# A change to a kernel

A Trainium2 kernel in raw Bass. Each change is traced through the code before it is run; then its result is given, and at the end why.

## The inputs

From the reference program:

~~~python
kernel_name = 'mk_prb_d2_jaxref_r8_f5b2c4'
~~~

The reference program's inputs, by name, type and shape:

~~~text
L0_attn_x: float32 [16, 256, 128]
L0_attn_Wq: float32 [128, 128]
L0_attn_Wk: float32 [128, 128]
L0_attn_Wv: float32 [128, 128]
L0_attn_Wo: float32 [128, 128]
L0_ffn_Wg: float32 [128, 8]
L0_ffn_bg: float32 [8]
L0_ffn_W1: float32 [8, 128, 512]
L0_ffn_b1: float32 [8, 512]
L0_ffn_W2: float32 [8, 512, 128]
L0_ffn_b2: float32 [8, 128]
L1_attn_w_qkv: float32 [128, 384]
L1_attn_w_proj: float32 [128, 128]
L1_attn_b_proj: float32 [128]
L1_ffn_W_r: float32 [128, 128]
L1_ffn_W_k: float32 [128, 128]
L1_ffn_W_v: float32 [128, 128]
L1_ffn_mu_r: float32 [128]
L1_ffn_mu_k: float32 [128]
~~~

## The kernel

This version passes the check below. Parts that the changes do not touch are left out, as marked.

~~~python
import functools
from contextlib import ExitStack
import numpy as np
import concourse.bass as bass
from concourse import mybir
P = 128
D = 128
H, DH = 16, 8
B, T = 16, 256
TOK = B * T
NT = TOK // P
GT = 4
NG = NT // GT
NE, HID, TOPK = 8, 512, 2
# ... lines 15 to 53 left out
def build(nc, x_in, Wq, Wk, Wv, Wo, Wg, bg, W1, b1, W2, b2, w_qkv, w_proj, b_proj, W_r, W_k, W_v,
# ... lines 55 to 57 left out
    ALU, ACT, AX = mybir.AluOpType, mybir.ActivationFunctionType, mybir.AxisListType
    ds = bass.ds
    st = ExitStack()
    def sbuf(name, shape, dt=f32):
        return st.enter_context(nc.sbuf_tensor(name, shape, dt))
    def sem(name):
        return st.enter_context(nc.semaphore(name))
# ... lines 65 to 67 left out
    def const(name):
        lo, hi = CONSTS[name]
        return cst[:, lo:hi]
    def passing(name):
        lo, hi = CONSTS[name]
        return cq[:, lo - NKEPT:hi - NKEPT]
    ident = const("ident")
# ... lines 75 to 79 left out
    NQ = 3 * D + NE
    DA = D + H
    NW = 2 * D + DA
    qkv = sbuf("qkv", [P, NT * NW])
    qkv3 = qkv[:, :].rearrange("p (n c) -> p n c", c=NW)
# ... lines 85 to 90 left out
    w_in = sbuf("w_in", [P, NQ])
# ... lines 92 to 136 left out
    E9 = DH + 1
    HED = H * E9 * DH
    outer = [sbuf(f"outer{n}", [P, HED])[:, :] for n in range(2)]
    high = [sbuf(f"high{n}", [P, HED], f32r)[:, :] for n in range(3)]
    low = [sbuf(f"low{n}", [P, HED], f32r)[:, :] for n in range(3)]
    def kept(r, p):
        return 2 if r else p
# ... lines 144 to 151 stand in the diff
        return b[:, lo * NT * NE:(lo + n) * NT * NE]
    chosen = phi_all[:, 0:TOPK * (NT + 1) * NE // 2].bitcast(bf16).rearrange("p (k a e) -> p k a e", k=TOPK, e=NE)
    oh = chosen[:, :, 1:, :]
    lg, eqs = (routing(outer[1], n, 1).rearrange("p (a e) -> p a e", e=NE) for n in (2, 3))
    masked, behind = (routing(cq, n, 1).rearrange("p (a e) -> p a e", e=NE) for n in (0, 1))
    prod = routing(cq, 2, 2).rearrange("p (k a e) -> p k a e", k=TOPK, e=NE)
# ... lines 158 to 164 left out
    in_outer = [outer[0].bitcast(f16)[:, n * NSP * N8:(n + 1) * NSP * N8] for n in range(NHOT + 1)]
# ... lines 166 to 173 left out
    rden = sbuf("rden", [P, 2 * H])[:, :].rearrange("p (t h) -> p t h", t=2)
    def row(n):
        return r32[:, n, :]
    late = sbuf("late", [P, 2 * D + 2 * P + 2 * H * E9])
# ... lines 178 to 183 stand in the diff
    gate_of_all = yT0[:, 0:NT * NE].rearrange("p (a e) -> p a e", e=NE)
    ps_all = st.enter_context(nc.psum_tensor("banks", [P, 8 * 512], f32))
    ps = [ps_all[:, n * 512:(n + 1) * 512] for n in range(8)]
# ... lines 187 to 206 left out
    rope_ready, rot_ready, rot_last, exp_part, phi_parts, phi_ready = (
        sem("rope_ready"), sem("rot_ready"), sem("rot_last"), sem("exp_part"), sem("phi_parts"), sem("phi_ready"))
    xg_in = [sem(f"xg_in{n}") for n in range(NX)]
    w1_in = [sem(f"w1_in{n}") for n in range(NX)]
    w2_in = sem("w2_in")
    xgT_ps, xgT_ready, up_ps, gelu_ready = sem("xgT_ps"), sem("xgT_ready"), sem("up_ps"), sem("gelu_ready")
# ... lines 213 to 223 stand in the diff
        return not isinstance(g, int) or g >= n
    def till(g, n):
        return not isinstance(g, int) or g <= n
# ... lines 227 to 234 left out
    def deviation(pool, layer, g, n):
        pool.wait_ge(ln_mv[layer], g + 1)
        step = 3 * g - (layer == 0 and g > 0)
        nc.gpsimd.tensor_tensor(ve[n][:, :], mv[n][:, :, 1], eps4[:, :], ALU.add).then_inc(deviation_step[layer], 1)
# ... lines 239 to 243 left out
        nc.gpsimd.tensor_tensor(minus[n][:, :], mv[n][:, :, 0], rstd[n][:, :], ALU.mult).then_inc(deviation_step[layer], 1)
        pool.wait_ge(deviation_step[layer], step + 3)
        nc.gpsimd.tensor_tensor(shift[n][:, :], zero4[:, :], minus[n][:, :], ALU.subtract).then_inc(rstd_ready[layer], 1)
# ... lines 247 to 260 left out
    def normalise_first(v):
        v.wait_ge(deviation_step[0], 2)
        for k in range(GT):
            nc.vector.tensor_scalar(xn[0][:, k, :], x_sb[:, k, :], mv[0][:, k, 0:1], rstd[0][:, k:k + 1],
                                    ALU.subtract, ALU.mult).then_inc(xn_ready[0], 1)
    def keep_warm(n, bank=2):
        for _ in range(n):
            nc.tensor.matmul(ps[bank], zeros_bf[:, :], zeros_bf[:, :].unsqueeze(1).broadcast_to([P, 4, P]),
                             start=True, stop=True)
    def xT_first(pe):
        for h in range(2):
            for t in range(2):
                pe.wait_ge(xn_ready[0], 2 * h + t + 1)
                last = nc.tensor.transpose(ps[h][:, t * P:(t + 1) * P], xn[0][:, 2 * h + t, :], ident)
            last.then_inc(xT_ps, 1)
            keep_warm(1)
    def xT_tensor(pe, g, p):
        pe.wait_ge(xn_ready[0], g + GT)
        pe.wait_ge(xT_ready, max(g, 2))
        for k in range(GT):
            last = nc.tensor.transpose(ps[p][:, k * P:(k + 1) * P], xn[g % NB][:, k, :], ident)
# ... lines 282 to 286 left out
    def values1_half(pe, g, h, p):
# ... lines 288 to 290 left out
        for t in range(2):
            last = nc.tensor.matmul(ps[6 + h][:, t * NV:(t + 1) * NV], xT[p][:, 2 * h + t, :], w_in[:, 2 * D:NQ],
# ... lines 293 to 296 left out
    def queries1_tensor(pe, g, h, p):
        if g * 2 + h >= 3:
            pe.wait_ge(rope_ready, g * 2 + h - 2)
        for t in range(2):
            last = nc.tensor.matmul(qk_bank(g, h)[:, t * 2 * D:(t + 1) * 2 * D], xT[p][:, 2 * h + t, :], w_in[:, 0:2 * D],
# ... lines 302 to 308 left out
    def xT_scalar(act, g, p):
# ... lines 310 to 312 left out
        nc.scalar.copy(xT[p][:, :, :].rearrange("p a b -> p (a b)"), ps[p]).then_inc(xT_ready, 1)
# ... lines 314 to 332 left out
    def place_biases(act):
        act.wait_ge(bias_rows, 16 * 18)
        nc.scalar.copy(bias[:, :], bias_raw).then_inc(bias_ready, 1)
# ... lines 336 to 347 left out
    def rope_sum_vector(v, g, f):
        v.wait_ge(rope_ready, g * 2 + 2)
        a, b = rope_terms(g, f)
        nc.vector.tensor_tensor(a, a, b, ALU.add).then_inc(rot_last, 1)
    def exp_relu(act, g):
        if g in BY_VECTOR:
            act.wait_ge(rot_last, 2 * BY_VECTOR.index(g) + 2)
        else:
            act.wait_ge(rot_ready, g + 1)
        nc.scalar.activation(qk_exp[:, ds(g * GT, GT), :], qkv3[:, ds(g * GT, GT), 0:2 * D], ACT.Exp).then_inc(exp_part, 1)
# ... lines 358 to 377 left out
    def turns_tensor(pe):
        pe.wait_ge(turn_key, 1)
        pe.wait_ge(v_raw, NG * 2)
        nc.tensor.matmul(ps[6][:, 0:NSP], ones_r[:, :].bitcast(f32), by_turn[:, 0, :], start=True, stop=True
# ... lines 382 to 387 left out
    READY_AT = (20, 25)
    SUMS_AT = tuple(1 + i * 33 // 16 + 2 * sum(i > n for n in READY_AT) for i in range(NT + 2))
# ... lines 390 to 398 left out
    def gather_y(pool, g, n):
        k, i = n // GT, g * GT + n % GT
        if n == 0:
            for m in range(NX):
                pool.wait_ge(ye_out[m], 16 * len(range(m, slots_till(g), NX)))
            pool.wait_ge(phi_ready, 2 * (g + 1))
# ... lines 405 to 413 left out
    def store(sp, base, s, at):
        j, n = slot(base, s), s % NX
        sp.wait_ge(ye_ready, j + 1)
        sp.dma_start(y_dram.rearrange("(s r) d -> s r d", r=P)[ds(at, 1), :, :].rearrange("a r d -> r (a d)"), ye[n][:, :]
# ... lines 418 to 425 left out
    def xg_transpose(pe, base, s):
# ... lines 427 to 430 left out
        batches = sum(at + 2 < j for at in Y_STEP)
        if batches:
            pe.wait_ge(yT_ready, batches)
        nc.tensor.transpose(ps[6][:, 0:P], xg[n][:, :], ident).then_inc(xgT_ps, 1)
    SLOT_BANKS = (4, 7, 3)
    def slot_bank(j):
        return ps[SLOT_BANKS[j % 3]]
    def up(pe, base, s):
# ... lines 439 to 443 left out
        for c in range(NC):
            last = nc.tensor.matmul(slot_bank(j)[:, c * P:(c + 1) * P], w1[n][:, c * P:(c + 1) * P], xgT[p][:, :],
                                    start=True, stop=True)
        last.then_inc(up_ps, 1)
    def down(pe, base, s, e):
        j, p = slot(base, s), s % 2
# ... lines 450 to 455 stand in the diff
                                    start=(c == 0), stop=(c == NC - 1))
        last.then_inc(down_ps, 1)
    def xgT_copy(act, base, s):
# ... lines 459 to 462 left out
        nc.scalar.copy(xgT[p][:, :], ps[6][:, 0:P]).then_inc(xgT_ready, 1)
    def gelu(act, base, s, e):
# ... lines 465 to 468 left out
        for c in range(NC):
            last = nc.scalar.activation(hidT[p][:, c, :], slot_bank(j)[:, c * P:(c + 1) * P], ACT.Gelu_apprx_tanh,
                                        bias=b1T[:, ds(e * NC + c, 1)])
        last.then_inc(gelu_ready, 1)
# ... lines 473 to 478 stand in the diff
    def some(base, s):
        return not isinstance(base, int) or 0 <= base + s < NS
# ... lines 481 to 509 left out
    def phi(v, b, p):
        v.wait_ge(phi_parts, b // 2 + 1)
        nc.vector.scalar_tensor_tensor(out=phib[p][:, :, :], in0=qk_exp[:, ds(b * 2, 2), :], scalar=1.0,
                                       in1=qkv3[:, ds(b * 2, 2), 0:2 * D], op0=ALU.min, op1=ALU.add).then_inc(phi_ready, 1)
    def outer_of(r):
        return outer[r].rearrange("p (e h d) -> p e h d", e=E9, d=DH)
    def attn_keys(act, b, r, p):
        act.wait_ge(phi_ready, b + 1)
# ... lines 518 to 525 stand in the diff
        k = phib[p][:, r, D:2 * D].rearrange("p (h d) -> p h d", d=DH)
        vv = qkv3[:, b * 2 + r, 2 * D:3 * D].rearrange("p (e h) -> p e h", h=H)
# ... lines 528 to 535 stand in the diff
                                k.unsqueeze(1).broadcast_to([P, DH, H, DH]),
                                vv.unsqueeze(3).broadcast_to([P, DH, H, DH]), ALU.mult).then_inc(outer_ready, 1)
    def attn_high(act, b, r, p):
        i = b * 2 + r
# ... lines 540 to 579 stand in the diff
        v.wait_ge(cum_ps, i + 1)
# ... lines 581 to 596 stand in the diff
    def attn_divide(v, b):
        v.wait_ge(rden_ready, b + 1)
        if from_(b, 1):
            v.wait_ge(yT_ps, b)
        nc.vector.scalar_tensor_tensor(out=y_tok.rearrange("p (t h e) -> p t h e", t=2, e=DH),
                                       in0=rden.unsqueeze(3).broadcast_to([P, 2, H, DH]), scalar=1.0 / EPS_DEN,
                                       in1=sums[:, :, :, 0:DH], op0=ALU.min, op1=ALU.mult).then_inc(y_ready, 1)
    def attn_transpose(pe, b):
# ... lines 605 to 607 left out
        if b % 2 == 0:
            nc.tensor.transpose(ps[6][:, 3 * P:4 * P], gate_row[:, b * NGR:(b + 2) * NGR], ident)
        for t in range(2):
            last = nc.tensor.transpose(ps[6][:, P + t * P:P + (t + 1) * P], y_tok[:, t * P:(t + 1) * P], ident)
        last.then_inc(yT_ps, 1)
    def attn_yT(act, b):
# ... lines 614 to 616 left out
        if b % 2 == 0:
            nc.scalar.copy(gT[:, :], ps[6][:, 3 * P:4 * P])
        nc.scalar.copy(yT0, ps[6][:, P:3 * P]).then_inc(yT_ready, 1)
    def attn_tokens_bank(pe):
        nc.tensor.matmul(ps[5][:, 0:2 * D], zeros_bf[:, :], zeros_bf[:, :].unsqueeze(1).broadcast_to([P, 2, P]),
                         start=True, stop=False, skip_group_check=True).then_inc(tokens_bank, 1)
    def attn_tokens(act, b):
# ... lines 624 to 627 left out
        nc.scalar.copy(ps[5][:, 0:2 * D].rearrange("p (t c) -> p t c", t=2), x_sb[:, 2 * b:2 * b + 2, :]
                       ).then_inc(tokens_put, 1)
    def attn_project(pe, b):
# ... lines 631 to 637 left out
        cols = slice(b % 2 * 2 * D, (b % 2 + 1) * 2 * D)
        nc.tensor.matmul(ps[5][:, 0:2 * D], gT[:, :], bias[:, cols], start=False, stop=True,
                         skip_group_check=True).then_inc(o_ps, 1)
    def attn_x(act, b):
        act.wait_ge(o_ps, b + 1)
        nc.scalar.copy(x_sb[:, 2 * b:2 * b + 2, :], ps[5][:, 0:2 * D].rearrange("p (t c) -> p t c", t=2)
                       ).then_inc(x_attn, 1)
    Y_STEP = [SUMS_AT[2 * b + 2] + 1 for b in range(B)]
    def steps(eng, expert_step, even, odd, first=None, second=None, third=None, last=None):
        for j in range(-2, SUMS_AT[-1] + 2):
            if first and j == SUMS_AT[0] - 2:
                first()
            between = None
            if j == SUMS_AT[0] - 2:
                between = second
            elif j == SUMS_AT[0] - 1:
                between = third
            elif j in SUMS_AT:
                between = functools.partial(even, SUMS_AT.index(j))
            elif j - 1 in SUMS_AT:
                between = functools.partial(odd, SUMS_AT.index(j - 1))
            elif last and j == SUMS_AT[NT] - 1:
                between = last
            expert_step(eng, 0, j, between=between, batch=Y_STEP.index(j) if j in Y_STEP else None)
    at = [0]
    def view(n):
        at[0] += n
        return qkv[:, at[0] - n:at[0]]
# ... lines 666 to 671 left out
    v_aug = view(GT * DA).rearrange("p (n c) -> p n c", c=DA)
    kvm = view(2 * DA).rearrange("p (b c) -> p b c", c=DA)
    rcp = view(GT * H).rearrange("p (n h) -> p n h", h=H)
# ... lines 675 to 678 left out
    res = [outer[p][:, 0:GP] for p in range(2)]
    assert at[0] <= NT * NW
    kv_bank = ps_all[:, 2 * 512:4 * 512].rearrange("p (n c) -> p n c", c=2 * D)
    nd_bank = ps_all[:, 6 * 512:8 * 512].rearrange("p (n c) -> p n c", c=256)
    y_in = [sem(f"y_in{g}") for g in range(NG)]
    x1_part, x1_tile = sem("x1_part"), sem("x1_tile")
    xT2_ps, xT2_ready, mu_x, mixed = sem("xT2_ps"), sem("xT2_ready"), sem("mu_x"), sem("mixed")
    q_ps, kv_ps, r_ps, kf_ps = sem("q_ps"), sem("kv_ps"), sem("r_ps"), sem("kf_ps")
# ... lines 687 to 693 stand in the diff
    out_done = [sem("out_done0"), sem("out_done1")]
    y1_half, yT1_half_ps, yT1_half, pr_half, res_half = (
        sem("y1_half"), sem("yT1_half_ps"), sem("yT1_half"), sem("pr_half"), sem("res_half"))
# ... lines 697 to 699 left out
    def combine(v, g, lo=0, hi=GT):
        def part(n, k):
            i = g * GT + n
            return nc.vector.scalar_tensor_tensor(out=x_sb[:, i, :], in0=y_moe[:, i, k, :], scalar=sel[k][:, i:i + 1],
                                                  in1=x_sb[:, i, :], op0=ALU.mult, op1=ALU.add)
# ... lines 705 to 715 left out
    def xT2_transpose(pe, g):
# ... lines 717 to 719 left out
        else:
            pe.wait_ge(cq_ready, NT)
        if from_(g, 3):
            pe.wait_ge(yT1_ready, g - 2)
        for n in range(GT):
            last = nc.tensor.transpose(ps[1][:, n * P:(n + 1) * P], xn[g % NB][:, n, :], ident)
# ... lines 726 to 728 left out
    def xT2_copy(act, g, p):
# ... lines 730 to 733 left out
        nc.scalar.copy(xT2_of(p)[:, :, 1:T + 1], ps[1].rearrange("p (b t) -> p b t", t=T)).then_inc(xT2_ready, 1)
# ... lines 735 to 742 left out
    def mix(v, g, p):
        v.wait_ge(mu_x, g + 1)
        for m in range(2):
            t = mix_t[p][m].rearrange("p (b t) -> p b t", t=T)
            last = nc.vector.scalar_tensor_tensor(out=t, in0=xT2_of(p)[:, :, 0:T], scalar=one_mu[:, m:m + 1],
                                                  in1=t, op0=ALU.mult, op1=ALU.add)
        last.then_inc(mixed, 1)
# ... lines 750 to 756 stand in the diff
        v.wait_ge(qparts, g + 1)
        if from_(g, 1):
            v.wait_ge(nd_ps, g)
        nc.vector.scalar_tensor_tensor(out=phi_q, in0=e_q, scalar=1.0, in1=r_q, op0=ALU.min, op1=ALU.add
                                       ).then_inc(phiq_ready, 1)
    def square_keys(v, g):
        v.wait_ge(relu_ready, g + 1)
        if from_(g, 1):
# ... lines 765 to 771 stand in the diff
                                const("head_mask").unsqueeze(1).broadcast_to([P, 2, DA]), ALU.mult
                                ).then_inc(KV_ready, 1)
    def divide(v, g):
        v.wait_ge(nd_ps, g + 1)
        nc.vector.reciprocal(rcp, nd_bank[:, :, D:DA]).then_inc(rcp_ready, 1)
        v.wait_ge(rcp_ready, g + 1)
        if from_(g, 1):
            v.wait_ge(yT1_ps, g)
        nc.vector.tensor_tensor(y1.rearrange("p (n h d) -> p n h d", h=H, d=DH),
                                nd_bank[:, :, 0:D].rearrange("p n (h d) -> p n h d", d=DH),
                                rcp.unsqueeze(3).broadcast_to([P, GT, H, DH]), ALU.mult).then_inc(y1_ready, 1)
    def ffn(v, g, p):
# ... lines 784 to 787 left out
        nc.vector.scalar_tensor_tensor(out=res[p], in0=tanh_r, scalar=1.0, in1=ps[5], op0=ALU.add, op1=ALU.mult
                                       ).then_inc(ffn_ready, 1)
    def add_x1(pool, g, p):
        pool.wait_ge(ffn_ready, g + 1)
        nc.gpsimd.tensor_tensor(res[p], res[p], x1_of(g), ALU.add).then_inc(rest_ready, 1)
    def finish(v, g, p):
        v.wait_ge(rest_ready, g + 1)
        v.wait_ge(pr_ps, g + 1)
        nc.vector.tensor_tensor(res[p], ps[4], res[p], ALU.add).then_inc(res_ready, 1)
    def k_scalar(act, g):
# ... lines 798 to 804 stand in the diff
    def q_scalar(act, g):
        act.wait_ge(q_ps, g + 1)
        if from_(g, 1):
# ... lines 808 to 810 left out
    def yT1_copy(act, g):
# ... lines 812 to 814 left out
        nc.scalar.copy(yT1, ps[1]).then_inc(yT1_ready, 1)
# ... lines 816 to 824 left out
        nc.scalar.activation(tanh_r, ps[4], ACT.Tanh, scale=0.5).then_inc(tanh_ready, 1)
    def kv_tensor(pe, g, p):
# ... lines 827 to 829 left out
        else:
            pe.wait_ge(ye_ready, NS - 2)
            pe.wait_ge(cq_ready, NT)
# ... lines 833 to 836 left out
    def q_tensor(pe, g, p):
        if from_(g, 1):
            pe.wait_ge(y1_ready, g)
# ... lines 840 to 843 left out
    def y1_transpose(pe, g):
        pe.wait_ge(y1_ready, g + 1)
        pe.wait_ge(xT2_ready, min(g + 3, NG) if isinstance(g, int) else g + 3)
        for n in range(GT):
            last = nc.tensor.transpose(ps[1][:, n * P:(n + 1) * P], y1[:, n * P:(n + 1) * P], ident)
# ... lines 849 to 861 left out
    def keys_tensor(pe, g, p):
        if from_(g, 1):
            pe.wait_ge(ffn_ready, g)
        else:
            pe.wait_ge(x_attn, B)
        nc.tensor.matmul(ps[5], wT[:, 2, :], mix_t[p][1], start=True, stop=True).then_inc(kf_ps, 1)
    def project2_tensor(pe, g):
        pe.wait_ge(yT1_ready, g + 1)
        pe.wait_ge(tanh_ready, min(g + 2, NG) if isinstance(g, int) else g + 2)
        nc.tensor.matmul(ps[4], ones_r[:, :], bias[:, BIASP:NBIAS].unsqueeze(1).broadcast_to([P, GT, D]),
# ... lines 872 to 874 left out
                                    start=False, stop=(n == GT - 1), skip_group_check=True)
        last.then_inc(pr_ps, 1)
    def KV_tensor(pe, g):
# ... lines 878 to 884 stand in the diff
                last = nc.tensor.matmul(ps[0][:, b * 256:b * 256 + DA], phi_k[:, n * D:(n + 1) * D],
                                        v_aug[:, n, :], start=(r == 0), stop=(r == 1))
        last.then_inc(KV_ps, 1)
    def values_tensor(pe, g):
        pe.wait_ge(kact_ready, g + 1)
        for n in range(GT):
            last = nc.tensor.matmul(ps[5][:, n * P:(n + 1) * P], k_act[:, n * P:(n + 1) * P], wT[:, 3, :],
# ... lines 892 to 898 stand in the diff
        for n in range(GT):
            last = nc.tensor.matmul(nd_bank[:, n, 0:DA], phi_q[:, n * P:(n + 1) * P], kvm[:, n // 2, :],
                                    start=True, stop=True)
        last.then_inc(nd_ps, 1)
    AHEAD2 = 3
    def group_tensor(pe, g, p):
# ... lines 905 to 908 left out
        if g and till(g, NG - 2):
# ... lines 910 to 922 left out
    def last_tensor(pe):
# ... lines 924 to 933 left out
        for h in range(2):
            pe.wait_ge(y1_half, h + 1)
            for n in range(h * HALF, (h + 1) * HALF):
                last = nc.tensor.transpose(ps[2 * h + 1][:, n * P:(n + 1) * P], y1[:, n * P:(n + 1) * P], ident)
            last.then_inc(yT1_half_ps, 1)
        project2_tensor(pe, g - 1)
        for h in range(2):
            nc.tensor.matmul(out_half(h), ones_r[:, :], bias[:, BIASP:NBIAS].unsqueeze(1).broadcast_to([P, HALF, D]),
# ... lines 942 to 949 left out
    def last_scalar(act):
# ... lines 951 to 957 left out
        for h in range(2):
            act.wait_ge(yT1_half_ps, h + 1)
            nc.scalar.copy(yT1_last[:, h * HALF * P:(h + 1) * HALF * P], ps[2 * h + 1][:, h * HALF * P:(h + 1) * HALF * P]
                           ).then_inc(yT1_half, 1)
    def last_vector(v):
# ... lines 963 to 967 left out
        v.wait_ge(nd_ps, g + 1)
        nc.vector.reciprocal(rcp, nd_bank[:, :, D:DA]).then_inc(rcp_ready, 1)
        v.wait_ge(rcp_ready, g + 1)
        v.wait_ge(yT1_ps, g)
        for h in range(2):
            tiles = slice(h * HALF, (h + 1) * HALF)
            nc.vector.tensor_tensor(y1[:, h * HALF * P:(h + 1) * HALF * P].rearrange("p (n h d) -> p n h d", h=H, d=DH),
                                    nd_bank[:, tiles, 0:D].rearrange("p n (h d) -> p n h d", d=DH),
# ... lines 976 to 979 left out
        nc.vector.tensor_tensor(res[p], res[p], x1_of(g), ALU.add).then_inc(rest_last, 1)
        finish(v, g - 1, 1 - p)
        v.wait_ge(rest_last, 1)
        for h in range(2):
            half = res[p][:, h * HALF * P:(h + 1) * HALF * P]
            v.wait_ge(pr_half, h + 1)
            nc.vector.tensor_tensor(half, out_half(h), half, ALU.add).then_inc(res_half, 1)
# ... lines 987 to 1038 left out
    with nc.Block() as block:
        @block.sync
        def _(sp):
# ... lines 1042 to 1051 left out
            sp.dma_start(cq[:, 0:NCONST - NKEPT], consts[:, NKEPT:]).then_inc(passing_in, 16)
# ... lines 1053 to 1057 left out
            sp.dma_start(bg_sb[:, :], bg.rearrange("(a e) -> a e", a=1).broadcast_to([P, NE])).then_inc(bias_in, 16)
# ... lines 1059 to 1067 left out
            def spread_biases(lo, hi):
                for n in range(lo, hi):
                    for q in range(4):
                        at = (4 * n + q) * NE
# ... lines 1072 to 1080 left out
            for g in range(2, NG):
# ... lines 1082 to 1087 left out
                if g == 6:
                    spread_biases(2, 4)
                    for n in range(2):
                        at = 2 * NE * n
# ... lines 1092 to 1128 left out
        def _(act):
# ... lines 1130 to 1132 left out
            act.dma_start(w_in[:, 3 * D:NQ], Wg).then_inc(wts_in, 16)
            act.wait_ge(wT_ps, 1)
            nc.scalar.copy(w_in[:, 0:2 * D], ps[4][:, 0:2 * P])
            nc.scalar.copy(w_in[:, 2 * D:3 * D].rearrange("p (e h) -> p h e", h=H),
                           ps[4][:, 2 * P:3 * P].rearrange("p (h e) -> p h e", e=DH)).then_inc(wT_ready, 1)
# ... lines 1138 to 1163 left out
            nc.scalar.copy(b1T[:, :], ps[1][:, 0:NE * NC]).then_inc(w_late_ready, 1)
# ... lines 1165 to 1168 left out
            nc.scalar.copy(slot_no2[:, :, :], ps[7][:, 0:NSP].unsqueeze(2).broadcast_to([P, NSP, 2])
                           ).then_inc(slot_no_ready, 1)
            for g in BY_SCALAR:
# ... lines 1172 to 1175 left out
                for k in range(GT):
                    at = slice(k // 2, N8 // 2, GT // 2)
                    last = nc.scalar.activation(hot_val[g % NHOT][:, at, 0:n, k % 2], hot_hi[g % NHOT][:, at, 0:n, k % 2],
                                                ACT.Copy, scale=const("token_by_tile")[:, g * GT + k:g * GT + k + 1])
# ... lines 1180 to 1186 left out
            def even(i):
# ... lines 1188 to 1196 left out
            def odd(i):
# ... lines 1198 to 1216 left out
            def third():
                attn_high(act, 0, 1, 0)
            steps(act, lambda act, base, s, between=None, batch=None: expert_scalar(act, base, s, expert, between, batch),
                  even, odd,
                  first=first, second=second, third=third, last=last)
# ... lines 1222 to 1224 left out
        def _(pool):
# ... lines 1226 to 1240 left out
            pool.wait_ge(idx_ready, 1)
            for j in range(AHEAD):
                gather(pool, j)
# ... lines 1244 to 1251 stand in the diff
                for g in range(2):
                    if j == SUMS_AT[READY_AT[g]] + 7:
                        deviation(pool, 1, g, g)
# ... lines 1255 to 1257 left out
        def _(pe):
# ... lines 1259 to 1262 left out
            for n in range(3):
                last = nc.tensor.transpose(ps[4][:, n * P:(n + 1) * P], w_raw[:, n, :], ident)
# ... lines 1265 to 1281 left out
            for n in range(4):
                nc.tensor.transpose(ps[0][:, n * P:(n + 1) * P], w_raw[:, 3 + n, :], ident)
            nc.tensor.transpose(ps[1][:, 0:NE * NC], w_raw[0:NE * NC, 7, :], ident[0:NE * NC, 0:NE * NC]
# ... lines 1285 to 1308 left out
            def even(i):
                if i >= 3 and i % 2:
                    attn_project(pe, i // 2 - 1)
                if i == NT:
# ... lines 1313 to 1325 stand in the diff
        def _(v):
            TT, TS, RED = nc.vector.tensor_tensor, nc.vector.tensor_scalar, nc.vector.tensor_reduce
            nc.vector.memset(zeros_bf[:, :], 0.0).then_inc(zeros_ready, 1)
# ... lines 1329 to 1343 left out
            def choose():
                def per_tile(a):
                    return a.unsqueeze(2).broadcast_to([P, NT, NE])
                def per_expert(a):
                    return a.unsqueeze(1).broadcast_to([P, NT, NE])
                v.wait_ge(v_raw, NT // 2)
                v.wait_ge(bias_in, 16 * 5)
                TT(lg, qkv3[:, :, 3 * D:NQ], per_expert(bg_sb[:, :]), ALU.add).then_inc(logits_read, 1)
                v.wait_ge(logits_read, 1)
                cur, less = lg, behind
                for k in range(TOPK):
                    best, at = row(k), row(2)
                    done(RED(best, cur, AX.X, ALU.max))
                    done(TT(less, cur, per_tile(best), ALU.subtract))
                    done(nc.vector.scalar_tensor_tensor(out=eqs, in0=less, scalar=0.0,
                                                        in1=per_expert(const("first")), op0=ALU.is_equal, op1=ALU.mult))
                    done(RED(at, eqs, AX.X, ALU.max))
                    TT(oh[:, k, :, :], per_expert(const("first")), per_tile(at), ALU.is_equal).then_inc(rank_in, 1)
                    if k == 0:
                        v.wait_ge(rank_in, 1)
                        done(nc.vector.scalar_tensor_tensor(out=masked, in0=oh[:, 0, :, :], scalar=-BIG,
                                                            in1=behind, op0=ALU.mult, op1=ALU.add))
# ... lines 1366 to 1379 left out
            TS(one_mu[:, :], mu[:, :], -1.0, 1.0, ALU.mult, ALU.add)
# ... lines 1381 to 1383 left out
            done(nc.vector.tensor_tensor_scan(pre, keep, counts, 0.0, ALU.mult, ALU.add))
            by_expert = pre.rearrange("p (e a) -> p e a", e=NE)
            done(TS(e8i[:, 0, :], by_expert[:, :, NT], float(P - 1), None, ALU.add))
            done(TS(e8i[:, 1, :], e8i[:, 0, :], 7, None, ALU.logical_shift_right))
            ends = e8[:, 0, :]
            done(nc.vector.tensor_tensor_scan(ends, e8[:, 1, :], e8i[:, 1, :], 0.0, ALU.mult, ALU.add))
            done(TT(e8[:, 1, :], ends, e8i[:, 1, :], ALU.subtract))
            nc.vector.scalar_tensor_tensor(out=places, in0=e8[:, 1, :].unsqueeze(1).broadcast_to([P, NT + 1, NE]),
                                           scalar=float(P), in1=by_expert.rearrange("p e a -> p a e"),
                                           op0=ALU.mult, op1=ALU.add).then_inc(places_ready, 1)
            v.wait_ge(places_ready, 1)
            v.wait_ge(rank_ps, 1)
            done(TT(place_of_all, tile_ranks, places[:, 0:NT, :], ALU.add))
            done(TT(prod, place_of_all.unsqueeze(1).broadcast_to([P, TOPK, NT, NE]), oh, ALU.mult))
            with nc.allow_low_precision(reason="whole numbers below 2 ** 14"):
                done(RED(ranki[:, 0, :, :], prod, AX.X, ALU.add))
# ... lines 1400 to 1415 left out
            TS(by_turn[:, 0, :], ident[:, 0:NSP], turn[:, 3:4], None, ALU.mult).then_inc(turn_key, 1)
# ... lines 1417 to 1422 left out
            def hot(o, numbers, n, at):
                return TT(o, numbers[:, 0:n, :].unsqueeze(1).broadcast_to([P, N8 // 2, n, 2]), pairs(at, n), ALU.is_equal)
            def pairs(a, n):
                return a.rearrange("p (j t) -> p j t", t=2).unsqueeze(2).broadcast_to([P, N8 // 2, n, 2])
# ... lines 1427 to 1440 left out
            done(RED(turn[:, 4:5], by_turn[:, 1, :], AX.X, ALU.add))
# ... lines 1442 to 1450 left out
            for g in range(NG):
                if g not in BY_SCALAR:
# ... lines 1453 to 1456 left out
                    TT(hot_val[g % NHOT][:, :, 0:n, :], hot_hi[g % NHOT][:, :, 0:n, :], pairs(token[:, g, :], n), ALU.mult
# ... lines 1458 to 1466 left out
            TS(slot_tok[:, :], ps[2][:, 0:NS], float(TOK // 2), None, ALU.add).then_inc(idx_ready, 1)
# ... lines 1468 to 1473 left out
            both = TT(oh[:, 0, :, :], oh[:, 0, :, :], oh[:, 1, :, :], ALU.add)
# ... lines 1475 to 1477 left out
            RED(row(5), masked, AX.X, ALU.add)
            v.wait_ge(route, n_route[0])
            v.wait_ge(bias_ready, 1)
            done(TT(gate_of_all, masked, oh[:, 0, :, :], ALU.mult))
            def gates():
                done(nc.vector.reciprocal(row(8), row(5)))
                done(TT(row(7), row(6), row(8), ALU.mult))
                done(nc.vector.scalar_tensor_tensor(out=row(9), in0=row(8), scalar=EPS_GATE, in1=row(7), op0=ALU.add, op1=ALU.add))
                done(nc.vector.reciprocal(row(3), row(9)))
                TT(sel[0][:, :], row(8), row(3), ALU.mult)
                done(TT(sel[1][:, :], row(7), row(3), ALU.mult))
                done(TT(gate_of_all, gate_of_all, sel[0][:, :].unsqueeze(2).broadcast_to([P, NT, NE]), ALU.mult))
            def split_gates():
                whole = gate_of_all.unsqueeze(2).broadcast_to([P, NT, 2, NE])
                done(nc.vector.tensor_copy(gate_parts[:, :, :, 0, :], whole))
                TT(gate_parts[:, :, :, 1, :], whole, gate_parts[:, :, :, 0, :].bitcast(f32), ALU.subtract
                   ).then_inc(gates_split, 1)
            def tile(b, r, p):
                i = b * 2 + r
                attn_apply(v, b, r, p)
# ... lines 1498 to 1503 stand in the diff
                if till(b, B - 2):
                    attn_low(v, b + 1, r, 1 - p)
                if r == 1 and till(b, B - 3):
# ... lines 1507 to 1510 left out
                attn_outer(v, 0, r, 0)
            gates()
# ... lines 1513 to 1518 stand in the diff
                    if 2 * b + r in READY_AT:
                        g = READY_AT.index(2 * b + r)
                        combine(v, g)
                        x1_moments(v, g)
                if b == B - 2:
                    for p in range(2):
                        nc.vector.memset(xT2_of(p)[:, :, 0:1], 0.0).then_inc(pads, 1)
                    nc.vector.memset(v_aug[:, :, D:DA], 1.0).then_inc(pads, 1)
# ... lines 1527 to 1535 left out
def kernel(**inputs):
# ... lines 1537 to 1546 left out
    out = nc.dram_tensor("out_0", (B, T, D), mybir.dt.float32, kind="ExternalOutput").ap()
# ... lines 1548 to 1550 left out
~~~

## The check

Each version is built for the chip and then run in the instruction-level simulator with its race detector on. The run must end, and the outputs must be finite and agree with the reference within bounds. A version can fail by a data race, a semaphore race, a deadlock, NaN or inf, wrong values, a read of memory that it has not written, or a refusal by the build. The simulator fills memory that was never written with NaN and refuses most reads of bytes that still belong to an earlier tile.

## Change 1, to the kernel above

~~~diff
--- before.py
+++ after.py
@@ -144,8 +144,9 @@
     w_raw = outer[0][:, 0:8 * P].rearrange("p (n c) -> p n c", c=P)
     tri_r = sbuf("tri_r", [P, P], f32r)
     ones_r = sbuf("ones_r", [P, P], f32r)
-    cq = sbuf("cq", [P, HED])[:, :]
-    cq4 = cq.rearrange("p (e h d) -> p e h d", e=E9, d=DH)
+    DK = DH + 1
+    cq = sbuf("cq", [P, E9 * H * DK])[:, :]
+    cq4 = cq.rearrange("p (e h d) -> p e h d", e=E9, d=DK)
     phi_all = sbuf("phi", [P, 2 * 2 * 2 * D])
     phib = [phi_all[:, p * 4 * D:(p + 1) * 4 * D].rearrange("p (t c) -> p t c", t=2) for p in range(2)]
     def routing(b, lo, n):
@@ -178,6 +179,8 @@
     y_tok, yT0 = late[:, 0:2 * D], late[:, 2 * D:2 * D + 2 * P]
     sums = late[:, 2 * D + 2 * P:].rearrange("p (t h e) -> p t h e", t=2, e=E9)
     gT = sbuf("gT", [P, P], f32r)
+    KV0 = w_in[:, 0:DA]
+    qT = w_in[:, DA:DA + P]
     bias_raw = late[:, 0:NBIAS]
     gate_row = xn_all[:, 2:4, :, :].rearrange("p n c f -> p (n c f)")
     gate_parts = gate_row.bitcast(f32r).rearrange("p (a c s e) -> p a c s e", a=NT, c=2, s=2)
@@ -213,11 +216,12 @@
     down_ps, ye_ready = sem("down_ps"), sem("ye_ready")
     ye_out = [sem(f"ye_out{n}") for n in range(NX)]
     y_filled = sem("y_filled")
-    high_ready, low_ready, low_third = sem("high_ready"), sem("low_ready"), sem("low_third")
+    high_ready, low_ready = sem("high_ready"), sem("low_ready")
     outer_ready, cum_ps, cq_ready, sums_ready, y_ready = (
         sem("outer_ready"), sem("cum_ps"), sem("cq_ready"), sem("sums_ready"), sem("y_ready"))
     rden_ready, yT_ps, yT_ready, o_ps, x_attn = (
         sem("rden_ready"), sem("yT_ps"), sem("yT_ready"), sem("o_ps"), sem("x_attn"))
+    KV_ps, KV_ready, qT_ready, rest_put = sem("KV_ps"), sem("KV_ready"), sem("qT_ready"), sem("rest_put")
     tokens_put, tokens_bank, den_ready = sem("tokens_put"), sem("tokens_bank"), sem("den_ready")
     ITS = NG // 2
     def from_(g, n):
@@ -450,6 +454,7 @@
         pe.wait_ge(gelu_ready, j + 1)
         if not from_(j, 1):
             pe.wait_ge(w2_in, 16 * NE)
+        attn_beside(pe, j, slot_bank(j))
         y = slot_bank(j)[:, 0:D]
         for c in range(NC):
             last = nc.tensor.matmul(y, hidT[p][:, c, :], w2_sb[:, ds(e * NC + c, 1), :],
@@ -473,6 +478,7 @@
     def out_copy(act, base, s):
         j, n = slot(base, s), s % NX
         act.wait_ge(down_ps, j + 1)
+        attn_beside_scalar(act, j, slot_bank(j))
         if from_(j, NX):
             act.wait_ge(ye_out[n], (base // NX + s // NX) * 16)
         nc.scalar.copy(ye[n][:, :], slot_bank(j)[:, 0:D]).then_inc(ye_ready, 1)
@@ -518,8 +524,6 @@
         if b >= 1:
             act.wait_ge(high_ready, b * 2 - 1 + r)
             act.wait_ge(low_ready, b * 2 - 1 + r)
-            if b * 2 + r > 2:
-                act.wait_ge(low_third, b * 2 - 2 + r)
         nc.scalar.copy(outer_of(r)[:, DH, :, :], phib[p][:, r, D:2 * D].rearrange("p (h d) -> p h d", d=DH)
                        ).then_inc(den_ready, 1)
     def attn_outer(v, b, r, p):
@@ -528,8 +532,6 @@
         if from_(b, 1):
             v.wait_ge(high_ready, b * 2 - 1 + r)
             v.wait_ge(low_ready, b * 2 - 1 + r)
-            if b * 2 + r > 2:
-                v.wait_ge(low_third, b * 2 - 2 + r)
         if r == 0:
             v.wait_ge(phi_ready, b + 1)
         nc.vector.tensor_tensor(outer_of(r)[:, 0:DH, :, :],
@@ -540,40 +542,60 @@
         act.wait_ge(outer_ready, i + 1)
         act.wait_ge(den_ready, i + 1)
         if from_(b, 2 - r):
-            act.wait_ge(cum_ps, b * 2 - (0 if r else 2))
+            act.wait_ge(cum_ps, b * 2 - (0 if r else 3))
         nc.scalar.copy(high[kept(r, p)], outer[r]).then_inc(high_ready, 1)
     def attn_low(v, b, r, p):
         v.wait_ge(high_ready, b * 2 + r + 1)
         n = kept(r, p)
-        cols = slice(0, HED if b * 2 + r == 0 else THIRD)
-        nc.vector.tensor_tensor(low[n][:, cols], outer[r][:, cols], high[n].bitcast(f32)[:, cols], ALU.subtract
-                                ).then_inc(low_ready, 1)
-    def attn_low_third(pool, i):
-        b, r = i // 2, i % 2
-        n = kept(r, b % 2)
-        pool.wait_ge(high_ready, i + 1)
-        if r == 1 and 1 <= b <= B - 2:
-            pool.wait_ge(phi_ready, b + 2)
-        pool.wait_ge(low_ready, i + 1)
-        pool.wait_ge(cum_ps, i)
-        nc.gpsimd.tensor_tensor(low[n][:, THIRD:HED], outer[r][:, THIRD:HED], high[n].bitcast(f32)[:, THIRD:HED],
-                                ALU.subtract).then_inc(low_third, 1)
+        nc.vector.tensor_tensor(low[n], outer[r], high[n].bitcast(f32), ALU.subtract).then_inc(low_ready, 1)
     NBANK, EB = 3, E9 // 3
-    THIRD = 2 * EB * D
+    NEXT = 512 + H
+    first_sums = ps_all[:, EB * D:EB * D + DA]
+    def attn_KV(pe, b):
+        pe.wait_ge(phi_ready, b + 1)
+        k = phib[b % 2][:, 0, D:2 * D]
+        nc.tensor.matmul(first_sums[:, 0:D], k, qkv3[:, 2 * b, 2 * D:3 * D], start=True, stop=True)
+        nc.tensor.matmul(first_sums[:, D:DA], k, ones_r[:, 0:H].bitcast(f32), start=True, stop=True).then_inc(KV_ps, 1)
+    def attn_mask_KV(v, b):
+        v.wait_ge(KV_ps, b + 1)
+        nc.vector.tensor_tensor(KV0.rearrange("p (e h) -> p e h", h=H), first_sums.rearrange("p (e h) -> p e h", h=H),
+                                const("head_mask")[:, P:P + H].unsqueeze(1).broadcast_to([P, E9, H]), ALU.mult
+                                ).then_inc(KV_ready, 1)
+    QT_AT = [0] + [SUMS_AT[2 * b - 1] for b in range(1, B)]
+    REST_AT = [SUMS_AT[0] + 1] + [SUMS_AT[2 * b] for b in range(1, B)]
+    def attn_beside(pe, j, bank):
+        if j in QT_AT:
+            b = QT_AT.index(j)
+            pe.wait_ge(phi_ready, b + 1)
+            nc.tensor.transpose(bank[:, D:2 * D], phib[b % 2][:, 1, 0:D], ident)
+        if j in REST_AT:
+            b = REST_AT.index(j)
+            pe.wait_ge(KV_ready, b + 1)
+            pe.wait_ge(qT_ready, b + 1)
+            nc.tensor.matmul(bank[:, D:D + DA], qT, KV0, start=True, stop=True)
+    def attn_beside_scalar(act, j, bank):
+        if j in QT_AT:
+            nc.scalar.copy(qT, bank[:, D:2 * D]).then_inc(qT_ready, 1)
+        if j in REST_AT:
+            b = REST_AT.index(j)
+            if b >= 1:
+                act.wait_ge(sums_ready, 2 * b)
+            nc.scalar.copy(cq4[:, :, :, DH], bank[:, D:D + DA].rearrange("p (e h) -> p e h", h=H)).then_inc(rest_put, 1)
     def attn_cumsum(pe, b, r, p):
         i = b * 2 + r
         if from_(i, 1):
             pe.wait_ge(cq_ready, i)
         pe.wait_ge(low_ready, i + 1)
-        parts = [(tri_r, kept(r, p))] + ([(ones_r, kept(0, p))] if r else [])
+        at = kept(r, p)
+        if r == 0 and b >= 1:
+            pe.wait_ge(KV_ready, b + 1)
+        if r == 1 and till(b, B - 2):
+            attn_KV(pe, b + 1)
         for n in range(NBANK):
             cols = slice(n * EB * D, (n + 1) * EB * D)
-            o = ps[n][:, 0:EB * D]
-            if n == NBANK - 1 and i >= 1:
-                pe.wait_ge(low_third, i)
-            for m, (w, at) in enumerate(parts):
-                nc.tensor.matmul(o, w[:, :], high[at][:, cols], start=(m == 0), stop=False)
-                last = nc.tensor.matmul(o, w[:, :], low[at][:, cols], start=False, stop=(m == len(parts) - 1))
+            o = ps_all[:, n * NEXT:n * NEXT + EB * D]
+            nc.tensor.matmul(o, tri_r[:, :], high[at][:, cols], start=True, stop=False)
+            last = nc.tensor.matmul(o, tri_r[:, :], low[at][:, cols], start=False, stop=True)
         last.then_inc(cum_ps, 1)
     def attn_apply(v, b, r, p):
         i = b * 2 + r
@@ -581,16 +603,19 @@
         if from_(i, 1):
             v.wait_ge(sums_ready, i)
         q = phib[p][:, r, 0:D]
-        cum = ps_all[:, 0:NBANK * 512].rearrange("p (n c) -> p n c", n=NBANK)[:, :, 0:EB * D]
-        nc.vector.tensor_tensor(cq.rearrange("p (n e c) -> p n e c", n=NBANK, c=D),
-                                cum.rearrange("p n (e c) -> p n e c", c=D),
-                                q.unsqueeze(1).unsqueeze(1).broadcast_to([P, NBANK, EB, D]), ALU.mult
-                                ).then_inc(cq_ready, 1)
+        cum = ps_all[:, 0:NBANK * NEXT].rearrange("p (n c) -> p n c", n=NBANK)[:, :, 0:EB * D]
+        nc.vector.tensor_tensor(cq.rearrange("p (n e h d) -> p n e h d", n=NBANK, h=H, d=DK)[:, :, :, :, 0:DH],
+                                cum.rearrange("p n (e h d) -> p n e h d", h=H, d=DH),
+                                q.rearrange("p (h d) -> p h d", d=DH).unsqueeze(1).unsqueeze(1)
+                                .broadcast_to([P, NBANK, EB, H, DH]), ALU.mult).then_inc(cq_ready, 1)
     def attn_sums(v, i, r):
         v.wait_ge(cq_ready, i + 1)
         if i >= 2 and r == 0:
             v.wait_ge(y_ready, i // 2)
-        nc.vector.tensor_reduce(sums[:, r, :, :].rearrange("p h e -> p e h"), cq4, AX.X, ALU.add).then_inc(sums_ready, 1)
+        if r == 1:
+            v.wait_ge(rest_put, i // 2 + 1)
+        nc.vector.tensor_reduce(sums[:, r, :, :].rearrange("p h e -> p e h"), cq4[:, :, :, 0:DK if r else DH], AX.X, ALU.add
+                                ).then_inc(sums_ready, 1)
     def attn_reciprocal(v, b):
         v.wait_ge(sums_ready, 2 * b + 2)
         nc.vector.reciprocal(rden, sums[:, :, :, DH]).then_inc(rden_ready, 1)
@@ -687,7 +712,7 @@
     qparts, kparts, v_ready = sem("qparts"), sem("kparts"), sem("v_ready")
     phiq_ready, phik_ready, kact_ready = sem("phiq_ready"), sem("phik_ready"), sem("kact_ready")
     relu_ready = sem("relu_ready")
-    KV_ps, KV_ready, nd_ps, rcp_ready, y1_ready = sem("KV_ps"), sem("KV_ready"), sem("nd_ps"), sem("rcp_ready"), sem("y1_ready")
+    nd_ps, rcp_ready, y1_ready = sem("nd_ps"), sem("rcp_ready"), sem("y1_ready")
     yT1_ps, yT1_ready = sem("yT1_ps"), sem("yT1_ready")
     tanh_ready, vf_ps, pr_ps = sem("tanh_ready"), sem("vf_ps"), sem("pr_ps")
     ffn_ready, rest_ready, res_ready = sem("ffn_ready"), sem("rest_ready"), sem("res_ready")
@@ -750,7 +775,7 @@
     def phi_k_vector(v, g):
         v.wait_ge(kparts, g + 1)
         if from_(g, 1):
-            v.wait_ge(KV_ps, g)
+            v.wait_ge(KV_ps, B + g)
         nc.vector.scalar_tensor_tensor(out=phi_k, in0=e_k, scalar=1.0, in1=r_k, op0=ALU.min, op1=ALU.add
                                        ).then_inc(phik_ready, 1)
     def phi_q_vector(v, g):
@@ -765,7 +790,7 @@
             v.wait_ge(vf_ps, g)
         nc.vector.tensor_tensor(k_act, k_relu, k_relu, ALU.mult).then_inc(kact_ready, 1)
     def mask_KV(v, g):
-        v.wait_ge(KV_ps, g + 1)
+        v.wait_ge(KV_ps, B + g + 1)
         if from_(g, 1):
             v.wait_ge(nd_ps, g)
         nc.vector.tensor_tensor(kvm, ps[0].rearrange("p (b c) -> p b c", b=2)[:, :, 0:DA],
@@ -798,7 +823,7 @@
         act.wait_ge(kv_ps, g + 1)
         if from_(g, 1):
             act.wait_ge(phik_ready, g)
-            act.wait_ge(KV_ps, g)
+            act.wait_ge(KV_ps, B + g)
         nc.scalar.activation(e_k.rearrange("p (n c) -> p n c", c=D), kv_bank[:, :, 0:D], ACT.Exp)
         nc.scalar.activation(r_k.rearrange("p (n c) -> p n c", c=D), kv_bank[:, :, 0:D], ACT.Relu).then_inc(kparts, 1)
         nc.scalar.copy(v_aug[:, :, 0:D], kv_bank[:, :, D:2 * D]).then_inc(v_ready, 1)
@@ -878,7 +903,7 @@
         pe.wait_ge(phik_ready, g + 1)
         pe.wait_ge(v_ready, g + 1)
         if from_(g, 1):
-            pe.wait_ge(KV_ready, g)
+            pe.wait_ge(KV_ready, B + g)
         for b in range(2):
             for r in range(2):
                 n = 2 * b + r
@@ -892,7 +917,7 @@
                                     start=True, stop=True)
         last.then_inc(vf_ps, 1)
     def nd_tensor(pe, g):
-        pe.wait_ge(KV_ready, g + 1)
+        pe.wait_ge(KV_ready, B + g + 1)
         pe.wait_ge(phiq_ready, g + 1)
         if from_(g, 1):
             pe.wait_ge(y1_ready, g)
@@ -1244,8 +1269,6 @@
             for j in range(NS):
                 if j + AHEAD < NS:
                     gather(pool, j + AHEAD)
-                if j in SUMS_AT[0:NT - 1]:
-                    attn_low_third(pool, SUMS_AT.index(j) + 1)
                 for q, at in enumerate(Y_AT):
                     if j == at:
                         gathers_y(pool, q, 1)
@@ -1313,13 +1336,15 @@
                     kv_tensor(pe, 0, 0)
                 if i < NT:
                     attn_cumsum(pe, i // 2, i % 2, i // 2 % 2)
+            def third():
+                attn_KV(pe, 0)
             def odd(i):
                 if i == NT:
                     xT2_transpose(pe, 1)
             def last():
                 xT2_transpose(pe, 0)
             steps(pe, lambda pe, base, s, between=None, batch=None: expert_tensor(pe, base, s, expert, between, batch),
-                  even, odd, last=last)
+                  even, odd, third=third, last=last)
             groups(pe, group_tensor)
             last_tensor(pe)
         @block.vector
@@ -1498,6 +1523,8 @@
                 if till(b, B - 2):
                     attn_outer(v, b + 1, r, 1 - p)
                 attn_sums(v, i, r)
+                if r == 1 and till(b, B - 2):
+                    attn_mask_KV(v, b + 1)
                 if r == 1:
                     attn_reciprocal(v, b)
                     attn_divide(v, b)
@@ -1513,6 +1540,7 @@
             attn_low(v, 0, 0, 0)
             split_gates()
             attn_low(v, 0, 1, 0)
+            attn_mask_KV(v, 0)
             for b in range(B):
                 for r in range(2):
                     tile(b, r, b % 2)
~~~

### Trace

1. Hunks in order.
 - `cq` becomes [P, 9*16*9], `cq4` gets d=9.
 - `KV0`, `qT` alias `w_in`.
 - `low_third` goes; `KV_ps`, `KV_ready`, `qT_ready`, `rest_put` are made earlier.
 - `down` and `out_copy` call `attn_beside` and `attn_beside_scalar` on the slot bank.
 - `attn_keys` and `attn_outer` lose `low_third` waits.
 - `attn_high` waits 2b-3 for r=0; `attn_low` covers all columns; the pool third is removed.
 - New `attn_KV`, `attn_mask_KV`; cumsum columns are spaced by 528 and drop the `ones_r` pair.
 - `attn_apply`, `attn_sums` use the 9-wide rows.
 - Phase two `KV_ps`/`KV_ready` waits gain B.
 - `third` on the tensor queue, `attn_mask_KV` calls on the vector queue.

2. Space. `cq` goes from 1152 to 1296 floats, 576 bytes per partition. `KV0` is `w_in` 0:144 and `qT` 144:272, within NQ = 392. Growth is small.

3. PSUM geometry. `first_sums` is columns 384:528: its first 128 end at 512 in bank 0, its last 16 are bank 1 columns 0:16. The cumsum outputs are 0:384, 528:912 and 1056:1440, in banks 0, 1, 2. No matmul crosses a bank, and no columns overlap. Each start/stop pair runs consecutively, so the Trainium skill's warning that `first_mm` clears the whole bank's bits harms no open group here.

4. Is the split of the sums right? For r=1 the deleted `ones_r` pair added the r=0 tile's total. Now `KV0` is k of tile 2b against values and ones, masked by head, and `qT` times `KV0` gives [token, (e h)]. It goes to `cq4[..., 8]`, which `attn_sums` includes only for r=1. The columns D:DA use `head_mask[:, P:P+H]`, one per head, and the mask repeats over e. The values are stored (e h). The algebra agrees.

5. Operand shape of `attn_apply`. Output, `cum` and q now have four free dims (n, e, h, d). Output merges to (neh, d), `cum` to (n, ehd), and q's h and d to hd. The Trainium skill mentions three 3-D patterns for a tensor_tensor layout; each operand fits after merging, and whether the builder merges is not shown. This remains a small risk.

6. Reuse of `high`/`low`. For r=0, `high[p]` was last read by cumsum 2b-4, so `cum_ps` at 2b-3 is enough: b=2 needs cumsum 0, count 1. For r=1, `high[2]` was last read by 2b-1, count 2b. `attn_low` follows `high_ready`, hence the same waits. `outer` is rewritten after `high_ready` and `low_ready`, and the single full-width subtract now increments the latter. Closed.

7. Slot banks. `down` first waits `gelu_ready` j+1, so the up result is consumed before D:2D or D:D+144 is written; `out_copy` waits `down_ps`, and matmuls complete in program order. SUMS_AT starts 1, 3, 5, 7. QT_AT is 0, 3, 7, ... and REST_AT is 2, 5, 9, ... So `qT` for b=1 is copied at 3, after REST 0 at 2. Late: QT 15 is SUMS_AT[29]=64, REST 15 is SUMS_AT[30]=1+61+4=66. Closed.

8. `KV0` and `cq4` column 8. Mask b+1 follows `attn_sums` r=1, which waits `rest_put` b+1, so REST b has read `KV0`. The scalar write for b waits `sums_ready` 2b, so sums 2b-1 has read the old column; for b=0 the REST matmul waited `KV_ready` 1, after the routing use of `cq` on the vector queue. `phib` is rewritten by phi after tile r=1 waited `cum_ps`, behind the transpose and the KV matmul on the tensor queue.

9. Deadlock? REST b at step SUMS_AT[2b] needs mask b, which needs sums 2b-1, which needs cumsum 2b-1 and `rest_put` b, both at earlier steps. For b=0, mask 0 needs `low_ready` 2 and so the scalar engine's `third` at step 0; REST 0 is at 2. Phase two offsets: B increments of `KV_ps` and of `KV_ready` come from b=0..15, so waits of B+g+1 fit.

10. Do vector reads of `first_sums` meet tensor writes to banks 0 and 1? Middle trip b=5: `attn_KV(5)` is issued in cumsum 9 after `cq_ready` 9, mask 5 runs after `cum_ps` 10, and cumsum 10 holds on `if r == 0 and b >= 1: pe.wait_ge(KV_ready, b + 1)`, that is 6. Ordered. Cumsum 11 needs `cq_ready` 11, later again.

11. First trip b=0. `third` issues `attn_KV(pe, 0)` at step 0. Cumsum 0 is at step 1. Its waits are `low_ready` 1 alone: `from_(i, 1)` is false and the `KV_ready` wait is skipped because b is 0. The vector queue runs `attn_low(v, 0, 0, 0)` (count 1), `split_gates()`, `attn_low(v, 0, 1, 0)` (count 2), then `attn_mask_KV(v, 0)`, which reads bank 0 columns 384:512 and bank 1 columns 0:16. Cumsum 0 may therefore write bank 0 columns 0:384 and bank 1 columns 16:400 while that read runs.

12. Does anything else order them? The first tensor wait on `KV_ready` is REST 0 in `down` of slot 2; the step loop's start at -2 points to step 2, after cumsum 0. The mask waits only `KV_ps` 1, not `cum_ps`. Cumsum 1 is held by `cq_ready` 1, but cumsum 0 is not. `expert_tensor` is left out; no printed line gives it such a wait. The Trainium skill's PSUM page states that a tensor write and a vector access on one bank and quadrant collide even at disjoint columns, and that nothing arbitrates. Columns being disjoint does not close it.

13. The certain unordered pair is cumsum 0 against the `first_sums` read of batch 0, met on every schedule as a missing order. The 4-free-dim operand is only a possibility. The forecast is a race report of a PSUM bank conflict between the tensor and vector engines.

Verdict before the run: it fails with a data race (chance of passing: 25 in 100).

### Result

The version failed with a data race.

~~~text
PsumBankConflict: PSUM bank conflict (core 0): DVE READ(banks) and the earlier PE WRITE(banks) both use PSUM bank 0, partitions 0-31, and nothing orders them: the earlier instruction is PE instruction #297 and engine DVE is only synchronized with PE instructions through #285.
Prior Instruction I-6183 :  PE Matmult out=[dt.float32@banks_set:[[4096, 128], [1, 384]]] in=[dt.float32r@low0_set:[[1152, 128], [1, 384]], dt.float32r@tri_r_set:[[128, 128], [1, 128]]] start_tensor_calc=False stop_tensor_calc=True tile_size=(128, 128) tile_position=(0, 0) 
Current Instruction I-11005 : DVE TensorTensor wait:S[KV_ps]>=1 out=[dt.float32@w_in_set:[[392, 128], [1, 144]]] in=[dt.float32@banks_set+384:[[4096, 128], [1, 144]], dt.float32@cst_set+256:[[346, 128], [0, 9], [1, 16]]] op=AluOpType.mult  update:S[KV_ready]++1
~~~

## Trying a fix

Steps 11 and 12 found this fault. The DVE read at `banks_set+384` waiting `KV_ps` >= 1 is `attn_mask_KV(v, 0)`; PE #297, reading `low0`, is cumsum 0 writing bank 0. Dropping the `b >= 1` exemption supplies the missing `KV_ready` order.

~~~diff
--- before.py
+++ after.py
@@ -588,5 +588,5 @@
         pe.wait_ge(low_ready, i + 1)
         at = kept(r, p)
-        if r == 0 and b >= 1:
+        if r == 0:
             pe.wait_ge(KV_ready, b + 1)
         if r == 1 and till(b, B - 2):
~~~

Cumsum 0 now starts after the increment of `KV_ready` that ends the first masked read, as every later even cumsum already does. The new risk is a deadlock: the wait needs `attn_KV(pe, 0)` and the scalar queue's `third`, both placed at step 0, before cumsum 0 at step 1, but the order inside `expert_scalar` is not printed. A hidden conflict around column 8 of `cq4` is a smaller risk. A pass is likely. Chance of passing: 77 in 100.

The patched version passed the check.

The run confirms that the new wait orders the pair and that cumsum 0 at step 1 does not deadlock on it; the patched version was not run on a chip. The patch cures the fault. It gives up the freedom of cumsum 0 to start on `low_ready` 1, ahead of the second `attn_low` and the first mask. That wait also delays the bank 2 matmuls, which the masked read does not touch.

## Why change 1 failed

The deciding rule is on the Trainium skill's PSUM page: a tensor write and a vector read conflict by bank and quadrant, even at disjoint columns. Before the change, in the printed lines, only `attn_apply` read these banks during the cumsums, and `cum_ps` and `cq_ready` ordered it both ways. On a chip the mask could read wrong values and the run end with an error if the two overlap in time (not run).

The trace in hindsight. Steps 11 and 12 decided it, and they hold: cumsum 0 has no `KV_ready` wait, the mask has no `cum_ps` wait, and disjoint columns do not help.

Step 12 rested partly on the left-out `expert_tensor`; the message settles that no unseen wait ordered the pair. Step 5's doubt about the operand with four free dimensions is settled for the builder, since the patched version leaves `attn_apply` unaltered and passes. Step 9's deadlock clearance covered REST 0 at step 2; the pass extends it to the new wait of cumsum 0 at step 1.

To carry over. When a change places a small matmul result in the spare columns of a bank that another matmul writes, check on every trip, the first included, that the reads of the one result and the writes of the other are ordered wherever they share a bank and quadrant, especially where a guard such as `b >= 1` skips the wait.
